# A change to a kernel

A Trainium2 kernel in raw Bass. Each change is traced through the code before it is run; then its result is given, and at the end why.

## The inputs

From the reference program:

~~~python
kernel_name = 'mk_seq_postln_d2_jaxref_r8_4fcd9f'
~~~

The reference program's inputs, by name, type and shape:

~~~text
L0_attn_x: float32 [4, 512, 128]
L0_attn_W_qkv: float32 [384, 128]
L0_attn_W_out: float32 [128, 128]
L0_ffn_shared_w1: float32 [512, 128]
L0_ffn_shared_w2: float32 [128, 512]
L0_ffn_experts_w1: float32 [8, 512, 128]
L0_ffn_experts_w2: float32 [8, 128, 512]
L0_ffn_gate_w: float32 [8, 128]
L1_attn_norm_w: float32 [128]
L1_attn_W_in: float32 [128, 512]
L1_attn_conv_w: float32 [256, 1, 4]
L1_attn_W_x: float32 [256, 96]
L1_attn_W_dt: float32 [64, 256]
L1_attn_b_dt: float32 [256]
L1_attn_A_log: float32 [256, 16]
L1_attn_D_param: float32 [256]
L1_attn_W_out: float32 [256, 128]
L1_ffn_w_router: float32 [128, 8]
L1_ffn_w_gate: float32 [8, 128, 512]
L1_ffn_w_up: float32 [8, 128, 512]
L1_ffn_w_down: float32 [8, 512, 128]
L1_ffn_ws_gate: float32 [128, 512]
L1_ffn_ws_up: float32 [128, 512]
L1_ffn_ws_down: float32 [512, 128]
~~~

## The kernel

This version passes the check below. Parts that the changes do not touch are left out, as marked.

~~~python
import numpy as np
import concourse.bass as bass
from concourse import mybir
from contextlib import ExitStack, contextmanager
F32 = mybir.dt.float32
BF16 = mybir.dt.bfloat16
I32 = mybir.dt.int32
U32 = mybir.dt.uint32
ALU = mybir.AluOpType
ACT = mybir.ActivationFunctionType
AXX = mybir.AxisListType.X
ds = bass.ds
P = 128
D = 128
NB = 4
S = 512
QT = S // P
T = NB * S
NT = T // P
NE = 8
HID = 512
HB = HID // P
ROUTED = (2 * T + NE * (P - 1)) // P
SLOTS = NT + ROUTED
ROWS = ROUTED * P
CLEAR = 3
XW = D + 2
BACK = 4 * T
# ... lines 29 to 34 left out
LN_EPS = 1e-5
RMS_EPS = 1e-6
SCALE = float(D) ** -0.5
NEVER = -3.0e38
class Steps:
    def __init__(self, eng, sem):
        self.eng, self.sem, self.n, self.marks = eng, sem, 0, 0
    def mark(self, ins):
        ins.then_inc(self.sem, 1)
        self.n = self.n + 1
        self.marks += 1
    def link(self, ins):
        self.mark(ins)
        self.eng.wait_ge(self.sem, self.n)
    @contextmanager
    def loop(self, lo, hi, per):
        base, before = self.n, self.marks
        with self.eng.Fori(0, hi - lo) as i:
# ... lines 53 to 58 left out
        self.sem, self.base = sem, base
    def at(self, n):
        return self.sem, n + self.base
def build(nc, a, out):
    ctx = ExitStack()
    with ctx:
# ... lines 65 to 69 left out
        xn_rows = nc.dram_tensor("xn_rows", (T, D), F32).ap()
        y_shared = nc.dram_tensor("y_shared", (T, D), F32).ap()
        y_choice = nc.dram_tensor("y_choice", (2 * T, D), F32).ap()
# ... lines 73 to 75 left out
        before = sb("before", [P, P])
        wq = sb("wq", [P, D]); wk = sb("wk", [P, D]); wv = sb("wv", [P, D]); woT = sb("woT", [P, D])
        wqk = sb("wqk", [P, D]); wvo = sb("wvo", [P, D])
        gate = [sb(f"gate{l}", [P, NE]) for l in range(2)]
        w1 = sb("w1", [P, (NE + 1) * HID])
# ... lines 81 to 94 left out
        w_out = sb("w_out", [P, EH, D])
        diag = sb("diag", [P, EH * KC, P])
        sel = sb("sel", [3 * BC, BC * P], BF16)
        normed = sb("normed", [P, QT, D])
        normT = sb("normT", [P, S])
        pre = sb("pre", [P, QT, D])
# ... lines 101 to 104 left out
        half = sb("half", [P, NT])
        eps = sb("eps", [P, 2, NT])
        logits = sb("logits", [P, NT, NE])
        rank8 = sb("rank8", [P, NE]); rank8i = sb("rank8i", [P, NE], I32)
        slot_row = sb("slot_row", [P, ROUTED]); slot_rowi = sb("slot_rowi", [P, ROUTED], I32)
# ... lines 110 to 115 left out
        gates = [sb(f"gates{k}", [P, NT]) for k in range(2)]
# ... lines 117 to 121 left out
        slot_ef = sb("slot_ef", [P, ROUTED])
        slot_m = sb("slot_m", [P, SLOTS])
        token = sb("token", [P, NT]); tokeni = sb("tokeni", [P, NT], I32)
        dest = sb("dest", [P, SLOTS], U32); choice = sb("choice", [P, SLOTS])
        slot_e = sb("slot_e", [P, SLOTS], I32)
        xin = [sb(f"xin{k}", [P, XW]) for k in range(4)]
        xT = [sb(f"xT{k}", [P, P]) for k in range(2)]
        wide = sb("wide", [P, 8 * HID])
        th, ga, hs, hT = ([wide[:, (2 * j + k) * HID:(2 * j + k + 1) * HID] for k in range(2)] for j in range(4))
        yout = [sb(f"yout{k}", [P, D]) for k in range(4)]
        work = sb("work", [P, 12 * 1024])
        def area(at, *shape):
            n = int(np.prod(shape))
            v = work[:, at:at + n]
            if len(shape) == 2:
                v = v.rearrange("p (a b) -> p a b", a=shape[0])
            return v
        past = area(11792, ROUTED, NE)
        xb = area(0, QT, D)
        xbT = area(512, S)
        qmT = area(1024, S)
        v_all = area(1536, T)
        probs = area(3584, QT, S)
# ... lines 145 to 153 stand in the diff
        u1 = area(4352, EH, S); u2 = area(5376, EH, S); u3 = area(6400, EH, S)
        delta = area(7424, EH, S); du = area(8448, EH, S)
        ssq = area(12032, NT); rms = area(12032 + NT, NT)
        res = area(9472, S)
        dA = [area(9984 + 1024 * k, EH, S) for k in range(2)]
        st, hc = ([wide[:, (2 * j + k) * EH * S:(2 * j + k + 1) * EH * S].rearrange("p (h t) -> p h t", h=EH)
                   for k in range(2)] for j in range(2))
        def halves_in(w, at):
            return w[:, at:at + EH * S].rearrange("p (h t) -> p h t", h=EH)
        dbu = [halves_in(w1, k * EH * S) for k in range(2)]
        yg = halves_in(w1, 2 * EH * S); one_w = halves_in(w1, 3 * EH * S)
        cc = [w2[:, k * S:(k + 1) * S] for k in range(2)]
        dts = w2[0:DTR, 2 * S:3 * S]
        hc += [halves_in(w2, (4 + k * EH) * S) for k in range(2)]
        d_diag = [wq, wk]
        hi = sb("hi", [3 * BC, S], BF16); mid = sb("mid", [3 * BC, S], BF16)
        parts = sb("parts", [3 * BC, S], BF16)
        ps = ctx.enter_context(nc.psum_tensor("ps", [P, 8, 512], F32))
        def bank(k, n=512):
            return ps[:, k, 0:n]
        def tile_of(ap, t):
            return ap[:, ds(t * D, D)]
        def x_tile(t):
            return x_all[:, ds(t * XW, D)]
        def x_seq(b):
            return x_all[:, ds(b * QT * XW, QT * XW)].rearrange("p (q w) -> p q w", w=XW)[:, :, 0:D]
        def tiles(ap):
            return ap.rearrange("p (q d) -> p q d", d=D)
        def layers(name, per_layer):
            s = sem(name)
            return [Share(s, l * per_layer) for l in range(2)]
# ... lines 185 to 187 left out
        zero_set = sem("zero_set"); xs_zeroed = sem("xs_zeroed")
        consts = sem("consts"); diag_set = sem("diag_set")
        w_ps = sem("w_ps"); w_set = sem("w_set")
        pool_step = sem("pool_step"); dve_step = sem("dve_step"); act_step = sem("act_step")
# ... lines 192 to 195 left out
        stats_set = layers("stats_set", NB); rstd_set = layers("rstd_set", NB)
        normed_set = layers("normed_set", NB); kept = layers("kept", NB)
        xs_stored = layers("xs_stored", 16 * NB)
        nT_ps = layers("nT_ps", NB); nT_set = layers("nT_set", NB)
        logit_ps = layers("logit_ps", NB); logits_set = layers("logits_set", NB)
        mask_set = layers("mask_set", 1); count_ps = layers("count_ps", 1)
        counts_taken = layers("counts_taken", 1)
        gap_set = layers("gap_set", 1); egap_set = layers("egap_set", 1)
        rows_set = layers("rows_set", 2); scattered = layers("scattered", 16 * 2 * NT)
        xin_loaded_ = [layers(f"xin_loaded{k}", 16 * fills(k)) for k in range(4)]
        xin_loaded = [[r[l] for r in xin_loaded_] for l in range(2)]
        x_ps = layers("x_ps", SLOTS); xT_set = layers("xT_set", SLOTS)
        h_ps = layers("h_ps", SLOTS); th_set = layers("th_set", SLOTS)
        hs_set = layers("hs_set", SLOTS); hT_ps = layers("hT_ps", SLOTS)
        hT_set = layers("hT_set", SLOTS); y_ps = layers("y_ps", SLOTS)
        yout_set = layers("yout_set", SLOTS)
        ys_stored_ = [layers(f"ys_stored{k}", 16 * NT // 4) for k in range(4)]
        ys_sent_ = [layers(f"ys_sent{k}", 16 * (fills(k) - NT // 4)) for k in range(4)]
        ys_sent = [[r[l] for r in ys_sent_] for l in range(2)]
        ys_stored = [[r[l] for r in ys_stored_] for l in range(2)]
# ... lines 216 to 223 stand in the diff
        conv_ps = sem("conv_ps"); conv_th = sem("conv_th"); z_th = sem("z_th"); xa_set = sem("xa_set")
        zs_set = sem("zs_set"); dtl_ps = sem("dtl_ps"); bc_ps = sem("bc_ps"); dts_set = sem("dts_set"); hi_set = sem("hi_set")
        parts_set = sem("parts_set"); dl_ps = sem("dl_ps"); soft_abs = sem("soft_abs"); soft_exp = sem("soft_exp")
        soft_ln = sem("soft_ln"); soft_fix = sem("soft_fix"); du_set = sem("du_set"); delta_set = sem("delta_set")
        b_ps = sem("b_ps"); c_ps = sem("c_ps"); dA_set = sem("dA_set"); cc_set = sem("cc_set")
        dbu_set = sem("dbu_set"); st_set = sem("st_set"); hc_set = sem("hc_set"); y_sum = sem("y_sum")
        yg_set = sem("yg_set"); o_ps = sem("o_ps"); o_added = sem("o_added")
        block = ctx.enter_context(nc.Block())
        LOOP_LO = NT + 4 + 1
        LOOP_TRIPS = (SLOTS - 2 - LOOP_LO) // 4
        COUNT_STEP, EGAP_STEP = -1, 1
        def slot_steps(loop, step):
            for i in range(-2, LOOP_LO):
                step(0, i)
            with loop as m:
                for k in range(4):
                    step(m, LOOP_LO + k)
# ... lines 241 to 246 stand in the diff
        def wait_pos(eng, s, value):
            if isinstance(value, int) and value <= 0:
                return
            eng.wait_ge(*s.at(value))
        @block.sync
        def _(sp):
            def load_seq(b):
                if not isinstance(b, int):
                    sp.wait_ge(xbT_ps, b)
                sp.dma_start(xb, a["x"][ds(b * S, S), :].rearrange("(q p) d -> p q d", p=P)).then_inc(xb_loaded, 16)
            def load_weights(done, *pairs):
                for dst, name in pairs:
                    sp.dma_start(dst[:], a[name]).then_inc(done, 16)
            load_seq(0)
            load_weights(ld_att, (wq, "wq"), (wk, "wk"), (wv, "wv"), (woT, "woT"))
            load_weights(ld_gate, (gate[0], "gate0"), (gate[1], "gate1"))
            sp.dma_start(x_all[:].rearrange("p (t w) -> p t w", w=XW)[:, :, 0:D],
                         a["x"].rearrange("(t p) d -> p t d", p=P)).then_inc(ld_x, 16)
            with sp.Fori(1, NB) as b:
                load_seq(b)
            load_weights(ld_ss, (norm_w, "norm_w"), (w_in, "w_in"), (conv, "conv"), (w_dtl, "w_dtl"), (w_bc3, "w_bc3"),
                         (w_dt, "w_dt"), (b_dt, "b_dt"), (a_log, "a_log"), (d_par, "d_par"), (w_out, "w_out"))
            def moe(l):
                def keep_rows(b):
                    sp.wait_ge(*normed_set[l].at(b + 1))
                    sp.dma_start(xn_rows[ds(b * S, S), :].rearrange("(q p) d -> p q d", p=P),
# ... lines 273 to 277 left out
                def load_own(i, k):
                    load(i, k, xn_rows[ds(i * P, P), :], D)
                def load_routed(i, k):
                    load(i, k, xs[l][ds((i - NT) * P, P), :], XW)
                with sp.Fori(0, NB - 1) as b:
# ... lines 283 to 288 left out
                with sp.Fori(0, (NT - 4) // 4) as m:
# ... lines 290 to 292 left out
                trips = ROUTED // 4
                with sp.Fori(0, trips) as m:
# ... lines 295 to 301 left out
                for b in range(NB):
                    if b >= 2:
                        sp.wait_ge(*gathered[l][b % 2].at(b // 2 * 48))
                    for dst, src in ((shared, y_shared[b * S:(b + 1) * S, :]), (y_k[0], y_choice[b * S:(b + 1) * S, :]),
                                     (y_k[1], y_choice[T + b * S:T + (b + 1) * S, :])):
                        sp.dma_start(tiles(dst[:, b * S:(b + 1) * S]), src.rearrange("(q p) d -> p q d", p=P))\
                            .then_inc(gathered[l][b % 2].sem, 16)
# ... lines 309 to 311 left out
            with sp.Fori(0, NB) as b:
                sp.wait_ge(*layer_out[1].at(b + 1))
                sp.dma_start(out[ds(b * S, S), :].rearrange("(q p) d -> p q d", p=P),
                             x_seq(b)).then_inc(out_stored, 16)
            sp.wait_ge(out_stored, 16 * NB)
        @block.tensor
        def _(pe):
# ... lines 319 to 346 left out
            def attend(b, first, final):
# ... lines 348 to 353 left out
                def turn(q):
                    pe.wait_ge(probs_set, b * QT + (q + 1))
                    if q > 0 or not first:
# ... lines 357 to 360 left out
                def context(q):
                    pe.wait_ge(pT_set, b * QT + (q + 1))
                    if q == 0 and not first:
                        pe.wait_ge(ctx_added, b)
                    for k in range(QT):
                        last = mm_(ps[:, 4, q * P:(q + 1) * P], pT[q % 2][:, k * P:(k + 1) * P],
                                   tile_of(v_all, b * QT + k), start=(k == 0), stop=(k == QT - 1))
# ... lines 368 to 373 left out
                if not first:
# ... lines 375 to 378 left out
            with pe.Fori(1, NB - 1) as b:
# ... lines 380 to 382 left out
            def moe(l):
                wa, wb, wc = ((w1, None, w2), (wg, wu, wd))[l]
# ... lines 385 to 394 left out
                def expert_of(i, k):
# ... lines 396 to 400 left out
                    if k not in expert:
                        expert[k] = pe.value_load(slot_e[0:1, ds(i, 1)], min_val=0, max_val=NE * HID)
                    return expert[k]
                def step(m, k):
# ... lines 405 to 410 left out
                    if valid(x):
# ... lines 412 to 414 left out
                        tr(bank(0, P), xin[q][:, 0:D], ident[:, :]).then_inc(x_ps[l].sem, 1)
                    if valid(h):
# ... lines 417 to 420 left out
                        last = mm_(bank(hbank[0] + p), xT[p][:, :], wa[:, ds(e, HID)], start=True, stop=True)
                        if wb is not None:
                            last = mm_(bank(hbank[1] + p), xT[p][:, :], wb[:, ds(e, HID)], start=True, stop=True)
# ... lines 424 to 433 left out
                    if valid(y):
# ... lines 435 to 438 left out
                        for j in range(HB):
                            last = mm_(bank(1, D), hT[p][:, j * P:(j + 1) * P], wc[:, ds(e + j * D, D)],
                                       start=(j == 0), stop=(j == HB - 1))
                        last.then_inc(y_ps[l].sem, 1)
                slot_steps(pe.Fori(0, LOOP_TRIPS), step)
# ... lines 444 to 457 left out
            def convolve(x, h, taps):
                if taps[0] == 0:
                    pe.wait_ge(xi_set, x * EH + (h + 1))
                for k in taps:
                    last = mm_(bank(5 - h), diag[:, h * KC + k, :], xi[:, h, k:k + S], start=(k == 0), stop=(k == KC - 1))
# ... lines 463 to 566 left out
            with pe.Fori(1, NB - 1) as b:
# ... lines 568 to 577 left out
        def _(act):
            A = nc.scalar.activation
            steps = Steps(act, act_step)
            def cp(dst, src, **kw):
                return A(dst, src, ACT.Copy, **kw)
# ... lines 583 to 589 left out
            def values(b):
                act.wait_ge(v_ps, b + 1)
                cp(v_all[:, ds(b * S, S)], bank(6)).then_inc(v_set, 1)
# ... lines 593 to 595 left out
            def attend(b, first, final):
                def soften(q):
                    act.wait_ge(nmax_set, b * QT + (q + 1))
                    A(probs[:, q, :], bank(q), ACT.Exp, bias=nmx[:, q:q + 1], scale=SCALE,
                      accum_out=rs[:, q:q + 1]).then_inc(probs_set, 1)
# ... lines 601 to 610 left out
                if not first:
# ... lines 612 to 615 left out
            act.dma_start(w1[:], a["w1"]).then_inc(ld_f0, 16)
            with act.Fori(1, NB - 1) as b:
# ... lines 618 to 621 left out
            def moe(l):
                def exp_gaps():
                    act.wait_ge(*gap_set[l].at(1))
                    A(egap[:, :], gap[:, :], ACT.Exp).then_inc(egap_set[l].sem, 1)
                    if l:
                        act.wait_ge(*gap_set[l].at(2))
                        A(sc[:, :, :], l2[:, :, :], ACT.Exp).then_inc(egap_set[l].sem, 1)
                def step(m, k):
# ... lines 630 to 632 left out
                        exp_gaps()
                    if valid(h):
                        p = (k + 1) % 2
                        act.wait_ge(*h_ps[l].at(h + 1))
                        wait_pos(act, hs_set[l], h - 1)
                        A(th[p], bank(4 + p), ACT.Tanh, scale=0.5).then_inc(th_set[l].sem, 1)
                    if valid(t):
                        p = k % 2
                        act.wait_ge(*hT_ps[l].at(t + 1))
                        wait_pos(act, y_ps[l], t - 1)
                        cp(hT[p], bank(2 + p)).then_inc(hT_set[l].sem, 1)
                    if valid(y):
                        q = (k - 1) % 4
                        act.wait_ge(*y_ps[l].at(y + 1))
                        if isinstance(y, int) and y < NT + 4:
                            wait_pos(act, ys_stored[l][q], y // 4 * 16)
                        else:
                            wait_pos(act, ys_sent[l][q], (m + ((k - 1) // 4 - NT // 4)) * 16)
                        A(yout[q][:, :], bank(1, D), ACT.Copy, scale=0.5).then_inc(yout_set[l].sem, 1)
                        if isinstance(y, int) and y < NT:
# ... lines 653 to 667 stand in the diff
            def scale_rows(x):
                for q in range(QT):
                    last = A(xn[:, q, :], x_tile(x * QT + q), ACT.Copy, scale=rms[:, ds(x * QT + q, 1)])
                last.then_inc(xn_set, 1)
            def take_xnT(x):
                act.wait_ge(xn_ps, x + 1)
                A(xnT, bank(5), ACT.Copy, scale=norm_w[:, 0:1]).then_inc(xnT_set, 1)
            def take_xi(x):
                for h in range(EH):
                    act.wait_ge(xi_ps, x * EH + (h + 1))
                    cp(xi[:, h, KC - 1:KC - 1 + S], bank(5 - h)).then_inc(xi_set, 1)
            def tanh_conv(x, h):
                act.wait_ge(conv_ps, x * EH + (h + 1))
                A(u1[:, h, :], bank(5 - h), ACT.Tanh).then_inc(conv_th, 1)
            def take_dt_low(x):
                act.wait_ge(dtl_ps, x + 1)
                cp(dts, ps[0:DTR, 5, :]).then_inc(dts_set, 1)
            def soft_parts(x):
                act.wait_ge(dl_ps, x + 1)
                act.wait_ge(xa_set, x * EH + EH)
                for h in range(EH):
                    steps.mark(A(u1[:, h, :], bank(4 + h), ACT.Abs, bias=b_dt[:, h:h + 1]))
                for h in range(EH):
                    last = A(u3[:, h, :], bank(4 + h), ACT.Relu, bias=b_dt[:, h:h + 1])
                last.then_inc(soft_abs, 1)
                act.wait_ge(act_step, steps.n)
                A(u2, u1, ACT.Exp, scale=-1.0).then_inc(soft_exp, 1)
# ... lines 695 to 697 left out
            def soft_log(x):
                act.wait_ge(soft_exp, x + 1)
                A(u1, u2, ACT.Ln, bias=1.0).then_inc(soft_ln, 1)
            def tanh_z(b):
                for h in range(EH):
                    act.wait_ge(z_ps, b * EH + (h + 1))
                    A(u2[:, h, :], bank(3 + h), ACT.Tanh, scale=0.5).then_inc(z_th, 1)
            def keep(b):
                act.wait_ge(*normed_set[1].at(b + 1))
                cp(x_seq(b), normed[:, :, :]).then_inc(kept[1].sem, 1)
            def decay(n, j):
                if not isinstance(n, int) or n >= 2:
                    act.wait_ge(st_set, n - 1)
                for h in range(EH):
                    lo = 1 if h else 0
                    last = A(dA[j % 2][:, h, lo:S], delta[:, h, lo:S], ACT.Exp, scale=a_neg[:, j + h * NS:j + h * NS + 1])
# ... lines 714 to 719 left out
            def states(b, after, before):
                act.wait_ge(delta_set, b + 1)
                decay(b * NS, 0)
                for j in range(NS):
# ... lines 724 to 729 left out
                        tanh_z(b)
                    if after:
                        if j == 7:
                            keep(b - 1)
                        if j == 8:
                            router(1, b - 1, 3)
                    if before:
                        if j == 1:
                            take_xnT(b + 1)
                        if j == 3:
                            take_xi(b + 1)
                        if j == 5:
                            tanh_conv(b + 1, 0)
                        if j == 7:
                            tanh_conv(b + 1, 1)
                        if j == 9:
                            take_dt_low(b + 1)
                        if j == 10:
                            soft_parts(b + 1)
                        if j == 12:
# ... lines 750 to 765 stand in the diff
            states(NB - 1, True, False)
            router(1, NB - 1, 3)
            keep(NB - 1)
            moe(1)
        @block.vector
        def _(dve):
            V = nc.vector
            steps = Steps(dve, dve_step)
            link = steps.link
            def take_qm(b):
                dve.wait_ge(qm_ps, b + 1)
                V.tensor_copy(qmT, bank(5)).then_inc(qmT_set, 1)
            def take_logits(l, b, k=6):
                dve.wait_ge(*logit_ps[l].at(b + 1))
                V.tensor_copy(logits[:].rearrange("p t e -> p (t e)")[:, ds(b * QT * NE, QT * NE)],
                              ps[:, k, 0:QT * NE]).then_inc(logits_set[l].sem, 1)
            def norm_stats(done):
                for q in range(QT):
                    steps.mark(V.bn_stats(stats[:, q, :], pre[:, q, :]))
                dve.wait_ge(dve_step, steps.n)
                V.tensor_copy(stats_n[:, :], stats[:, :, 0])
                for q in range(QT - 1):
                    V.bn_aggr(mv[:, q, :], stats[:, q, :])
                done(V.bn_aggr(mv[:, QT - 1, :], stats[:, QT - 1, :]))
            NORM_STEPS = QT
            def norm_apply(l, b):
                dve.wait_ge(*rstd_set[l].at(b + 1))
                for q in range(QT):
                    last = V.tensor_scalar(normed[:, q, :], pre[:, q, :], mv[:, q, 0:1], rstd[:, q:q + 1],
                                           ALU.subtract, ALU.mult)
# ... lines 796 to 799 left out
            def attend_norm(b):
                dve.wait_ge(ctx_ps, b * QT + QT)
                for q in range(QT):
                    last = V.scalar_tensor_tensor(out=pre[:, q, :], in0=ps[:, 4, q * P:(q + 1) * P],
                                                  scalar=rinv[:, q:q + 1], in1=x_tile(b * QT + q),
                                                  op0=ALU.mult, op1=ALU.add)
# ... lines 806 to 810 left out
            def attend(b, first, final):
                for q in range(QT):
                    dve.wait_ge(scores_ps, b * QT + (q + 1))
                    link(V.reduce_max(mx[:, q:q + 1], bank(q), AXX))
                    V.tensor_scalar(nmx[:, q:q + 1], mx[:, q:q + 1], -SCALE, None, ALU.mult).then_inc(nmax_set, 1)
                if not final:
                    take_qm(b + 1)
                if not first:
# ... lines 819 to 822 left out
                link(V.reciprocal(rinv, rs))
# ... lines 824 to 826 left out
            with steps.loop(1, NB - 1, QT + 1 + ATT_NORM) as b:
# ... lines 828 to 838 left out
            link(V.tensor_scalar(token[:, :], token[:, :], -1.0 / T, float(BACK // T), ALU.mult, ALU.add))
            x_words = x_all[:].rearrange("p (t w) -> p t w", w=XW)[:, :, D:XW]
            def moe(l):
# ... lines 842 to 846 left out
                def routing():
                    dve.wait_ge(*logits_set[l].at(NB))
                    src = logits
                    for k in range(2):
                        link(V.reduce_max(mm[k][:, :], src[:, :, :], AXX))
                        link(V.tensor_tensor(eq[:, :, :], src[:, :, :], over_e(mm[k][:, :]), ALU.is_equal))
                        link(V.tensor_tensor(sc[:, :, :], eq[:, :, :], over_t(rank8[:, :]), ALU.mult))
                        link(V.reduce_max(ms[k][:, :], sc[:, :, :], AXX))
                        link(V.tensor_tensor(oh[k][:, :, :], sc[:, :, :], over_e(ms[k][:, :]), ALU.is_equal))
                        if k == 0:
                            link(V.scalar_tensor_tensor(out=l2[:, :, :].rearrange("p t e -> p (t e)"),
                                                        in0=oh[0][:, :, :].rearrange("p t e -> p (t e)"), scalar=NEVER,
                                                        in1=logits[:, :, :].rearrange("p t e -> p (t e)"),
                                                        op0=ALU.mult, op1=ALU.add))
                            src = l2
                        yield
                    V.tensor_tensor(mask[:, :, :], oh[0][:, :, :], oh[1][:, :, :], ALU.add).then_inc(mask_set[l].sem, 1)
# ... lines 864 to 874 left out
                    link(V.tensor_tensor_scan(incl[:, :, :].rearrange(flat), carry[:, :, :].rearrange(flat),
                                              tot[:, :, :].rearrange(flat), 0.0, ALU.mult, ALU.add))
                    link(V.tensor_scalar(cnt_i[:, :], incl[:, :, NT - 1], float(P - 1), None, ALU.add))
                    link(V.tensor_scalar(cnt_i[:, :], cnt_i[:, :], 7, None, ALU.arith_shift_right))
                    yield
                    link(V.tensor_scalar(cnt[:, :], cnt_i[:, :], float(P), None, ALU.mult))
                    link(V.tensor_tensor_scan(ends[:, :], ones[:, 0:NE], cnt[:, :], 0.0, ALU.mult, ALU.add))
                    link(V.tensor_tensor(offs[:, :], ends[:, :], cnt[:, :], ALU.subtract))
                    link(V.tensor_tensor(incl[:, :, :], incl[:, :, :], tot[:, :, :], ALU.subtract))
                    link(V.tensor_tensor(pos[:, :, :], incl[:, :, :].rearrange("p e t -> p t e"),
                                         pos[:, :, :], ALU.add))
                    yield
                    link(V.tensor_tensor(pos[:, :, :], pos[:, :, :], over_t(offs[:, :]), ALU.add))
                    V.tensor_copy(x_words[:, :, 0], token[:, :])
                    V.tensor_copy(x_words[:, :, 1], ms[0][:, :])
                    for k in range(2):
                        link(V.tensor_tensor(posk[:, :, :], pos[:, :, :], oh[k][:, :, :], ALU.mult))
# ... lines 892 to 897 left out
                    shp = [P, ROUTED, NE]
# ... lines 899 to 901 left out
                    V.tensor_scalar(slot_m[:, NT:SLOTS], slot_ef[:, :], -1.0, float(NE), ALU.mult, ALU.add)
                    V.tensor_scalar(slot_e[:, NT:SLOTS], slot_ef[:, :], float(NE - 1), float(HID),
                                    ALU.min, ALU.mult).then_inc(rows_set[l].sem, 1)
                    yield
                    dve.wait_ge(*egap_set[l].at(1))
                    if l:
                        dve.wait_ge(*egap_set[l].at(2))
                        link(V.reduce_sum(zsum[:, :], sc[:, :, :], AXX))
                        link(V.tensor_scalar(zsum[:, :], zsum[:, :], 1e-8, 1.0, ALU.mult, ALU.add))
                        link(V.tensor_tensor(den[:, :], zsum[:, :], egap[:, :], ALU.add))
                    else:
                        link(V.tensor_scalar(den[:, :], egap[:, :], 1.0, None, ALU.add))
                    link(V.reciprocal(gates[0][:, :], den[:, :]))
                    link(V.tensor_tensor(gates[1][:, :], gates[0][:, :], egap[:, :], ALU.mult))
                    yield
                route = routing()
                def step(m, k):
# ... lines 919 to 923 left out
                    if valid(x) and (not isinstance(x, int) or x >= NT):
                        q = (k + 2) % 4
                        dve.wait_ge(*xin_loaded[l][q].at((m + (k + 2) // 4 + 1) * 16))
                        link(V.scalar_tensor_tensor(out=choice[:, ds(x, 1)], in0=xin[q][:, D + 1:XW],
                                                    scalar=slot_m[:, ds(x, 1)], in1=xin[q][:, D:D + 1],
                                                    op0=ALU.is_equal, op1=ALU.add))
                        V.tensor_scalar(dest[:, ds(x, 1)], choice[:, ds(x, 1)], -float(T), float(BACK + T),
                                        ALU.mult, ALU.add)
                    if valid(x):
                        p = k % 2
                        dve.wait_ge(*x_ps[l].at(x + 1))
                        wait_pos(dve, h_ps[l], x - 1)
                        V.tensor_copy(xT[p][:, :], bank(0, P)).then_inc(xT_set[l].sem, 1)
                    if valid(h):
                        p = (k + 1) % 2
                        dve.wait_ge(*th_set[l].at(h + 1))
                        wait_pos(dve, hT_ps[l], h - 1)
                        if l:
                            link(V.scalar_tensor_tensor(out=ga[p], in0=th[p], scalar=1.0, in1=bank(4 + p),
                                                        op0=ALU.add, op1=ALU.mult))
                            V.tensor_tensor(hs[p], ga[p], bank(6 + p), ALU.mult).then_inc(hs_set[l].sem, 1)
                        else:
# ... lines 946 to 981 stand in the diff
            V.memset(dA[1][:, 1, 0:1], 0.0).then_inc(a_set, 1)
            def activate(x, h):
                dve.wait_ge(conv_th, x * EH + (h + 1))
                V.scalar_tensor_tensor(out=xa[:, h, :], in0=u1[:, h, :], scalar=1.0, in1=bank(5 - h),
                                       op0=ALU.add, op1=ALU.mult).then_inc(xa_set, 1)
            def one_plus(x):
                dve.wait_ge(soft_exp, x + 1)
                V.tensor_scalar(one_w, u2, 1.0, -1.0, ALU.add, ALU.add).then_inc(fix_mid, 1)
            def split_bc(x):
                dve.wait_ge(hi_set, x + 1)
                link(V.tensor_tensor(res[0:3 * BC, :], ps[0:3 * BC, 3, :], hi[:, :], ALU.subtract))
                link(V.tensor_copy(mid[:, :], res[0:3 * BC, :]))
            def soft_sum(x):
                dve.wait_ge(soft_ln, x + 1)
                link(V.tensor_tensor(u3, u3, u1, ALU.add))
            def hand_over(x):
                if not isinstance(x, int) or x > 0:
                    dve.wait_ge(c_ps, x * NS)
                V.tensor_copy(parts[0:BC, :], hi[0:BC, :])
                V.tensor_copy(parts[BC:2 * BC, :], mid[BC:2 * BC, :])
# ... lines 1002 to 1006 left out
                V.tensor_tensor(delta, u3, u2, ALU.add).then_inc(delta_set, 1)
            def weigh_input(x):
                dve.wait_ge(delta_set, x + 1)
                link(V.tensor_tensor(du, delta, xa, ALU.mult))
            def activate_z(b):
                if not isinstance(b, int) or b > 0:
                    dve.wait_ge(yg_set, b)
                for h in range(EH):
                    dve.wait_ge(z_th, b * EH + (h + 1))
                    V.scalar_tensor_tensor(out=zs[:, h, :], in0=u2[:, h, :], scalar=1.0, in1=bank(3 + h),
                                           op0=ALU.add, op1=ALU.mult).then_inc(zs_set, 1)
            def gate_sum(b):
                dve.wait_ge(y_sum, b * NS + NS)
                dve.wait_ge(zs_set, b * EH + EH)
                V.scalar_tensor_tensor(out=yg, in0=ps[:, 6:8, :], scalar=0.5, in1=zs,
                                       op0=ALU.mult, op1=ALU.mult).then_inc(yg_set, 1)
            def add_residual(b):
                dve.wait_ge(o_ps, b + 1)
                V.scalar_tensor_tensor(out=pre[:, :, :], in0=x_seq(b), scalar=2.0,
                                       in1=tiles(bank(3)), op0=ALU.mult, op1=ALU.add).then_inc(o_added, 1)
                dve.wait_ge(o_added, b + 1)
                norm_stats(lambda ins: ins.then_inc(stats_set[1].sem, 1))
            def state(n, j, between):
# ... lines 1030 to 1032 left out
                V.tensor_tensor(dbu[j % 2], du, bank(j % 2).unsqueeze(1).to_broadcast([P, EH, S]), ALU.mult)\
# ... lines 1034 to 1039 left out
                V.tensor_tensor_scan(st[j % 2].rearrange("p h t -> p (h t)"),
                                     dA[j % 2].rearrange("p h t -> p (h t)"),
                                     dbu[j % 2].rearrange("p h t -> p (h t)"), 0.0,
                                     ALU.mult, ALU.add).then_inc(st_set, 1)
            def states(b, after, before):
                for j in range(NS):
# ... lines 1046 to 1050 left out
                                add_residual(b - 1)
                            if j == 6:
                                if not isinstance(b, int) or b > 1:
                                    reuse(1, b - 2)
                                norm_apply(1, b - 1)
                            if j == 10:
                                take_logits(1, b - 1, 3)
                        if j == 2:
                            activate_z(b)
                        if before:
                            if j in (7, 9):
                                activate(b + 1, (j - 7) // 2)
                            if j == 12:
                                one_plus(b + 1)
                            if j == 13:
                                split_bc(b + 1)
                            if j == 14:
                                soft_sum(b + 1)
                            if j == 15:
                                hand_over(b + 1)
# ... lines 1071 to 1078 stand in the diff
            hand_over(0)
            weigh_input(0)
            states(0, False, True)
            states(1, True, True)
            with steps.loop(2, NB - 1, NORM_STEPS + 4) as b:
                states(b, True, True)
            states(NB - 1, True, False)
            gate_sum(NB - 1)
            add_residual(NB - 1)
            reuse(1, NB - 2)
            norm_apply(1, NB - 1)
            take_logits(1, NB - 1, 3)
            moe(1)
        @block.gpsimd
        def _(pool):
            G = nc.gpsimd
            steps = Steps(pool, pool_step)
            link = steps.link
            link(G.memset(ident[:, :], 0.0))
            G.affine_select(out=ident[:, :], in_=ident[:, :], compare_op=ALU.not_equal, fill=1.0, base=0,
                            pattern=[[-1, P]], channel_multiplier=1).then_inc(consts, 1)
            G.memset(ones[:, :], 1.0).then_inc(consts, 1)
            pool.wait_ge(consts, 2)
            G.affine_select(out=before[:, :], in_=ones[:, :], compare_op=ALU.is_gt, fill=0.0, base=0,
                            pattern=[[1, P]], channel_multiplier=-1).then_inc(consts, 1)
            link(G.memset(half[:, :], -0.5))
            link(G.memset(eps[:, 0, :], LN_EPS))
            G.memset(eps[:, 1, :], RMS_EPS).then_inc(consts, 1)
            G.memset(zero, 0.0).then_inc(zero_set, 1)
            sel3 = sel[:].rearrange("r (j m) -> r j m", m=P)
            link(G.memset(sel[:], 0.0))
            for g in range(2):
                link(G.affine_select(out=sel3, in_=sel3, compare_op=ALU.not_equal, fill=1.0,
                                     base=-g * BC, pattern=[[-1, BC], [0, P]], channel_multiplier=1))
            G.affine_select(out=sel3, in_=sel3, compare_op=ALU.not_equal, fill=1.0,
                            base=-2 * BC, pattern=[[-1, BC], [0, P]], channel_multiplier=1).then_inc(consts, 1)
            G.iota(rank8i[:, :], pattern=[[-1, NE]], base=NE, channel_multiplier=0).then_inc(consts, 1)
            G.iota(tokeni[:, :], pattern=[[P, NT]], base=0, channel_multiplier=1).then_inc(consts, 1)
            G.iota(slot_rowi[:, :], pattern=[[P, ROUTED]], base=0, channel_multiplier=0).then_inc(consts, 1)
            def diagonals():
                pool.wait_ge(ld_ss, 160)
                link(G.tensor_scalar(conv[:, :, :], conv[:, :, :], 0.5, None, ALU.mult))
                for h in range(EH):
                    for k in range(KC):
                        G.tensor_scalar(diag[:, h * KC + k, :], ident[:, :], conv[:, h, k:k + 1], None, ALU.mult)\
                            .then_inc(diag_set, 1)
                    G.tensor_scalar(d_diag[h][:, :], ident[:, :], d_par[:, h:h + 1], None, ALU.mult)\
                        .then_inc(diag_set, 1)
            def inverse_std(l, b):
                pool.wait_ge(*stats_set[l].at(b + 1))
                link(G.tensor_tensor(mv[:, :, 1], mv[:, :, 1], eps[:, 0, 0:QT], ALU.add))
                G.tensor_tensor(rstd[:, :], mv[:, :, 1], half[:, 0:QT], ALU.pow).then_inc(rstd_set[l].sem, 1)
            def clear_rows(l, lo, hi):
                pool.dma_start(xs[l].rearrange("(p c) w -> p (c w)", p=P)[:, lo * XW:hi * XW],
                               zero[:, lo * XW:hi * XW]).then_inc(xs_zeroed, 16)
            def norm_attention():
                def one(b):
                    inverse_std(0, b)
                    pool.wait_ge(*normed_set[0].at(b + 1))
                    G.tensor_copy(x_seq(b), normed[:, :, :]).then_inc(kept[0].sem, 1)
                one(0)
                pool.wait_ge(zero_set, 1)
# ... lines 1141 to 1151 stand in the diff
                pool.wait_ge(soft_ln, x + 1)
                G.tensor_tensor(u2, u2, one_w, ALU.subtract).then_inc(soft_fix, 1)
            def states(b, after, before):
                for j in range(NS):
                    n = b * NS + j
                    pool.wait_ge(st_set, n + 1)
                    pool.wait_ge(cc_set, n + 1)
                    if not isinstance(n, int) or n >= 4:
                        pool.wait_ge(y_sum, n - 3)
                    G.tensor_tensor(hc[j % 4], st[j % 2],
                                    cc[j % 2].unsqueeze(1).to_broadcast([P, EH, S]), ALU.mult).then_inc(hc_set, 1)
                    if j == 4 and after:
                        inverse_std(1, b - 1)
# ... lines 1165 to 1172 stand in the diff
                states(NB - 1, True, False)
                inverse_std(1, NB - 1)
            def moe(l):
                pool.wait_ge(*rows_set[l].at(1))
                pool.wait_ge(*kept[l].at(NB))
                pool.wait_ge(xs_zeroed, 16 * (1 + l * ROUTED // CLEAR))
                for t in range(NT):
                    for k in range(2):
                        G.indirect_dma_start(out=xs[l], out_offset=bass.IndirectOffsetOnAxis(ap=rows[k][:, t:t + 1], axis=0),
                                             in_=x_all[:, t * XW:(t + 1) * XW], in_offset=None).then_inc(scattered[l].sem, 16)
                if l == 0:
                    diagonals()
                for y in range(NT, SLOTS):
                    if l == 0 and (y - NT) % CLEAR == 0:
                        clear_rows(1, y - NT, y - NT + CLEAR)
                    pool.wait_ge(*yout_set[l].at(y + 1))
                    G.indirect_dma_start(out=y_choice, out_offset=bass.IndirectOffsetOnAxis(ap=dest[:, y:y + 1], axis=0),
                                         in_=yout[y % 4][:, :], in_offset=None, bounds_check=2 * T - 1,
                                         oob_is_err=False).then_inc(ys_sent[l][y % 4].sem, 16)
            norm_attention()
# ... lines 1193 to 1195 left out
def kernel(**inputs):
# ... lines 1197 to 1199 left out
    put = {"x": a["L0_attn_x"].reshape(T, D)}
    qkv = a["L0_attn_W_qkv"].reshape(D, 3, D)
    put["wq"], put["wk"], put["wv"] = qkv[:, 0], qkv[:, 1], qkv[:, 2]
    put["woT"] = a["L0_attn_W_out"].T
    up = lambda w, shared: np.concatenate([w, shared[None]]).transpose(1, 0, 2).reshape(D, -1)
    down = lambda w, shared: (np.concatenate([w, shared[None]]).reshape(NE + 1, HB, P, D)
                              .transpose(2, 0, 1, 3).reshape(P, -1))
    put["gate0"] = a["L0_ffn_gate_w"].T
    put["w1"] = up(a["L0_ffn_experts_w1"].transpose(0, 2, 1), a["L0_ffn_shared_w1"].T)
    put["w2"] = down(a["L0_ffn_experts_w2"].transpose(0, 2, 1), a["L0_ffn_shared_w2"].T)
# ... lines 1210 to 1229 left out
    out = nc.dram_tensor("out", (T, D), F32, kind="ExternalOutput").ap()
    build(nc, args, out)
    r = run_bass_kernel_spmd(nc, [{f"in_{k}": v for k, v in put.items()}], core_ids=[0])
    return r.results[0]["out"].reshape(NB, S, D)
~~~

## The check

Each version is built for the chip and then run in the instruction-level simulator with its race detector on. The run must end, and the outputs must be finite and agree with the reference within bounds. A version can fail by a data race, a semaphore race, a deadlock, NaN or inf, wrong values, a read of memory that it has not written, or a refusal by the build. The simulator fills memory that was never written with NaN and refuses most reads of bytes that still belong to an earlier tile.

## Change 1, to the kernel above

~~~diff
--- before.py
+++ after.py
@@ -145,9 +145,10 @@
         pT = [area(5632 + 512 * k, S) for k in range(2)]
         mx = area(6656, QT); nmx = area(6660, QT); rs = area(6664, QT); rinv = area(6668, QT)
         zero = area(6720, ROUTED * XW)
-        shared = area(0, T)
-        y_k = [area(2048 + 2048 * k, T) for k in range(2)]
-        all_stats = area(6144, NT, 6); all_mv = area(6240, NT, 2); srt = area(6272, NT); inv = area(6288, NT)
+        shared = wide[:, 0:T]
+        y_k = [w1[:, k * T:(k + 1) * T] for k in range(2)]
+        all_stats, all_mv, srt, inv = (wide[:, T + at:T + at + NT * n] for at, n in ((0, 6), (96, 2), (128, 1), (144, 1)))
+        all_stats = all_stats.rearrange("p (t s) -> p t s", s=6); all_mv = all_mv.rearrange("p (t s) -> p t s", s=2)
         xn = area(0, QT, D); xnT = area(512, S)
         xi = area(1024, EH, S + KC - 1)
         xa = area(2304, EH, S); zs = area(3328, EH, S)
@@ -216,8 +217,8 @@
         gathered_ = [layers(f"gathered{k}", NB // 2 * 48) for k in range(2)]
         gathered = [[r[l] for r in gathered_] for l in range(2)]
         rms_mid = sem("rms_mid"); fix_mid = sem("fix_mid")
-        var_set = layers("var_set", 1)
-        std_set = layers("std_set", 1); layer_out = layers("layer_out", NB)
+        var_set = layers("var_set", 2)
+        std_set = layers("std_set", 2); layer_out = layers("layer_out", NB)
         out_stored = sem("out_stored")
         a_set = sem("a_set"); ssq_set = sem("ssq_set"); rms_set = sem("rms_set"); xn_set = sem("xn_set")
         xn_ps = sem("xn_ps"); xnT_set = sem("xnT_set"); xi_ps = sem("xi_ps"); z_ps = sem("z_ps"); xi_set = sem("xi_set")
@@ -241,6 +242,7 @@
             for i in range(LOOP_LO + 4 * LOOP_TRIPS, SLOTS + 1):
                 step(0, i)
         before_ps, tiles_ps = (ps[:, 0, P + k * NT * NE:P + (k + 1) * NT * NE] for k in range(2))
+        GROUPS = (((0, 1), (1, NB)), ((0, NB // 2), (NB // 2, NB)))
         def valid(i, n=SLOTS):
             return not isinstance(i, int) or 0 <= i < n
         ROUTE_STEPS = 9
@@ -653,15 +655,19 @@
                             act.wait_ge(*yout_set[l].at(y + 1))
                             act.dma_start(y_shared[y * P:(y + 1) * P, :], yout[q][:, :]).then_inc(ys_stored[l][q].sem, 16)
                 slot_steps(act.Fori(0, LOOP_TRIPS), step)
-                act.wait_ge(*var_set[l].at(1))
-                A(srt, all_mv[:, :, 1], ACT.Sqrt).then_inc(std_set[l].sem, 1)
-                if l == 0:
-                    with act.Fori(0, NB) as b:
-                        act.wait_ge(*layer_out[0].at(b + 1))
-                        for q in range(QT):
-                            last = A(tile_of(y_k[1], b * QT + q), x_tile(b * QT + q), ACT.Square, scale=D ** -0.5,
-                                     accum_out=ssq[:, ds(b * QT + q, 1)])
-                        last.then_inc(ssq_set, 1)
+                if l:
+                    for g in range(2):
+                        deviate(l, g)
+            def deviate(l, g):
+                first, end = GROUPS[l][g]
+                act.wait_ge(*var_set[l].at(g + 1))
+                A(srt[:, first * QT:end * QT], all_mv[:, first * QT:end * QT, 1], ACT.Sqrt).then_inc(std_set[l].sem, 1)
+            def squares(b):
+                act.wait_ge(*layer_out[0].at(b + 1))
+                for q in range(QT):
+                    last = A(tile_of(shared, b * QT + q), x_tile(b * QT + q), ACT.Square, scale=D ** -0.5,
+                             accum_out=ssq[:, b * QT + q:b * QT + q + 1])
+                last.then_inc(ssq_set, 1)
             moe(0)
             act.wait_ge(ld_ss, 160)
             A(a_neg[:, :], a_log[:, :], ACT.Exp).then_inc(a_set, 1)
@@ -750,16 +756,22 @@
                             take_hi(b + 1)
                         if j == 12:
                             soft_log(b + 1)
+            deviate(0, 0)
+            squares(0)
             act.wait_ge(rms_set, 1)
             scale_rows(0)
             take_xnT(0)
             take_xi(0)
+            deviate(0, 1)
             for h in range(EH):
                 tanh_conv(0, h)
             take_dt_low(0)
             soft_parts(0)
             soft_log(0)
             take_hi(0)
+            for b in range(1, NB):
+                squares(b)
+            act.wait_ge(rms_set, 2)
             states(0, False, True)
             with steps.loop(1, NB - 1, EH) as b:
                 states(b, True, True)
@@ -946,36 +958,49 @@
                             V.scalar_tensor_tensor(out=hs[p], in0=th[p], scalar=1.0, in1=bank(4 + p),
                                                    op0=ALU.add, op1=ALU.mult).then_inc(hs_set[l].sem, 1)
                 slot_steps(steps.loop(0, LOOP_TRIPS, 4 * l + 4), step)
-                for b in range(NB):
-                    own = [tile_of(shared, b * QT + q) for q in range(QT)]
-                    dve.wait_ge(*gathered[l][b % 2].at((b // 2 + 1) * 48))
-                    link(V.tensor_tensor(tiles(shared[:, b * S:(b + 1) * S]), x_seq(b),
-                                         tiles(shared[:, b * S:(b + 1) * S]), ALU.add))
-                    for k in range(2):
-                        for q in range(QT):
-                            t = b * QT + q
-                            steps.mark(V.scalar_tensor_tensor(out=own[q], in0=tile_of(y_k[k], t),
-                                                              scalar=gates[k][:, t:t + 1], in1=own[q],
-                                                              op0=ALU.mult, op1=ALU.add))
-                        dve.wait_ge(dve_step, steps.n)
+                if l:
+                    for b in range(NB):
+                        combine(l, b)
+                        if b == NB // 2 - 1:
+                            variances(l, 0)
+                        if b == NB // 2:
+                            norm_group(l, 0)
+                    variances(l, 1)
+                    norm_group(l, 1)
+            def combine(l, b):
+                own = [tile_of(shared, b * QT + q) for q in range(QT)]
+                dve.wait_ge(*gathered[l][b % 2].at((b // 2 + 1) * 48))
+                link(V.tensor_tensor(tiles(shared[:, b * S:(b + 1) * S]), x_seq(b),
+                                     tiles(shared[:, b * S:(b + 1) * S]), ALU.add))
+                for k in range(2):
                     for q in range(QT):
-                        steps.mark(V.bn_stats(all_stats[:, b * QT + q, :], own[q]))
+                        t = b * QT + q
+                        steps.mark(V.scalar_tensor_tensor(out=own[q], in0=tile_of(y_k[k], t), scalar=gates[k][:, t:t + 1],
+                                                          in1=own[q], op0=ALU.mult, op1=ALU.add))
                     dve.wait_ge(dve_step, steps.n)
-                    for t in range(b * QT, b * QT + QT):
-                        steps.mark(V.bn_aggr(all_mv[:, t, :], all_stats[:, t, :]))
+                for q in range(QT):
+                    steps.mark(V.bn_stats(all_stats[:, b * QT + q, :], own[q]))
                 dve.wait_ge(dve_step, steps.n)
-                V.tensor_scalar(all_mv[:, :, 1], all_mv[:, :, 1], LN_EPS, None, ALU.add).then_inc(var_set[l].sem, 1)
-                dve.wait_ge(*std_set[l].at(1))
-                link(V.reciprocal(inv, srt))
-                for b in range(NB):
+                for t in range(b * QT, b * QT + QT):
+                    steps.mark(V.bn_aggr(all_mv[:, t, :], all_stats[:, t, :]))
+            def variances(l, g):
+                first, end = GROUPS[l][g]
+                dve.wait_ge(dve_step, steps.n)
+                v = all_mv[:, first * QT:end * QT, 1]
+                V.tensor_scalar(v, v, LN_EPS, None, ALU.add).then_inc(var_set[l].sem, 1)
+            def norm_group(l, g):
+                first, end = GROUPS[l][g]
+                dve.wait_ge(*std_set[l].at(g + 1))
+                link(V.reciprocal(inv[:, first * QT:end * QT], srt[:, first * QT:end * QT]))
+                for b in range(first, end):
                     for t in range(b * QT, b * QT + QT):
                         last = V.tensor_scalar(x_tile(t), tile_of(shared, t), all_mv[:, t, 0:1], inv[:, t:t + 1],
                                                ALU.subtract, ALU.mult)
                     last.then_inc(layer_out[l].sem, 1)
             moe(0)
             reuse(0, NB - 1)
-            dve.wait_ge(*layer_out[0].at(NB))
             dve.wait_ge(a_set, 1)
+            dve.wait_ge(xs_zeroed, 16 * (1 + ROUTED // CLEAR))
             link(V.tensor_scalar(a_neg[:, :], a_neg[:, :], -1.0, None, ALU.mult))
             link(V.memset(xi[:, :, 0:KC - 1], 0.0))
             link(V.memset(dA[0][:, 1, 0:1], 0.0))
@@ -1071,8 +1096,15 @@
                     state(b * NS + j, j, between)
                 if before:
                     weigh_input(b + 1)
+            combine(0, 0)
+            variances(0, 0)
+            norm_group(0, 0)
+            for b in range(1, NB):
+                combine(0, b)
+            variances(0, 1)
             for h in range(EH):
                 activate(0, h)
+            norm_group(0, 1)
             one_plus(0)
             split_bc(0)
             soft_sum(0)
@@ -1141,11 +1173,13 @@
                 clear_rows(0, 0, ROUTED)
                 with steps.loop(1, NB, 1) as b:
                     one(b)
-            def inverse_rms():
-                pool.wait_ge(ssq_set, NB)
-                G.tensor_tensor(ssq, ssq, eps[:, 1, :], ALU.add).then_inc(rms_mid, 1)
-                pool.wait_ge(rms_mid, 1)
-                G.tensor_tensor(rms, ssq, half[:, :], ALU.pow).then_inc(rms_set, 1)
+            def inverse_rms(g):
+                first, end = GROUPS[0][g]
+                own = slice(first * QT, end * QT)
+                pool.wait_ge(ssq_set, end)
+                G.tensor_tensor(ssq[:, own], ssq[:, own], eps[:, 1, own], ALU.add).then_inc(rms_mid, 1)
+                pool.wait_ge(rms_mid, g + 1)
+                G.tensor_tensor(rms[:, own], ssq[:, own], half[:, own], ALU.pow).then_inc(rms_set, 1)
             def lost_part(x):
                 pool.wait_ge(soft_exp, x + 1)
                 pool.wait_ge(fix_mid, x + 1)
@@ -1165,8 +1199,9 @@
                     if j == 13 and before:
                         lost_part(b + 1)
             def state_space():
-                inverse_rms()
+                inverse_rms(0)
                 lost_part(0)
+                inverse_rms(1)
                 states(0, False, True)
                 with steps.loop(1, NB - 1, 1) as b:
                     states(b, True, True)
~~~

### Trace

1. The diff, in order.
- Areas: `shared` goes to wide 0..2048 and `y_k` to w1 0..2048 and 2048..4096. `all_stats`, `all_mv`, `srt`, `inv` go to wide 2048..2208.
- Semaphores: `var_set` and `std_set` get 2 per layer.
- `GROUPS`: layer 0 splits the sequences as (0,1),(1,4), layer 1 as (0,2),(2,4).
- Act: `deviate` and `squares` leave `moe`. `squares` dumps its main output into `shared`. The layer 0 calls are spread through the state-space prologue.
- DVE: `combine`, `variances`, `norm_group`. The wait on `layer_out[0].at(NB)` goes, and a wait on `xs_zeroed` comes in.
- DVE prologue: combine(0,0), norm of group 0, combines 1..3, both activates, then norm of group 1.
- Pool: `inverse_rms(g)` on slices, with `lost_part(0)` between the two groups.

2. Sizes. T = 2048 and NT = 16. `wide` has 8*512 = 4096 columns, and the last new one ends at 2048+144+16 = 2208. The offsets 0, 96, 128, 144 match widths 96, 32, 16, 16, so nothing overlaps. `w1` has 9*512 = 4608 columns and 4096 are used. No tensor is added.

3. Can the gather DMAs land in `wide` or `w1` while experts still use them? `shared` covers th (0..1024) and ga (1024..2048); the statistics cover part of hs[0] (2048..2560). In the loop `for b in range(NB)` the SP issues all three loads with no wait of its own for b < 2, so any wait for stored results stands before the loop, in omitted lines. The y_choice rows need every routed store. Such a store follows `pool.wait_ge(*yout_set[l].at(y + 1))`, which follows `y_ps`. That follows hT, hs, th and both matmuls of the slot, so expert reads of w1 and wide end before the loads. The exact waits are not printed, but the y_choice reads are unchanged and rest on the same ones.

4. Does a later tenant of those bytes collide in layer 0? st[0], st[1] take wide 0..2048 and hc[0] takes 2048..3072. `one_w` is w1 3072..4096, dbu 0..2048, yg 2048..3072. DVE writes `one_w` after `variances(0, 1)`, whose `dve.wait_ge(dve_step, steps.n)` covers every marked read of y_k. st comes after `dA_set`, which Act gives after `act.wait_ge(rms_set, 2)`. That needs ssq_set 4, hence layer_out 4 and all four `squares`. Both the last reads of `shared` and the junk writes into it therefore precede st. hc[0] follows st_set, so inv and all_mv are finished too. Layer 1 gathers only after its own experts, long after the state space.

5. `squares(b)` overwrites `shared` tiles of b. Their last reader is the normalising `tensor_scalar`; the fourth one carries `last.then_inc(layer_out[l].sem, 1)`, and the Trainium skill's PSUM page states that the Vector queue is strict FIFO. Act waits for b+1. Meanwhile combine(0,1..3) touches tiles 4..15, while squares(0) writes tiles 0..3. Disjoint.

6. The work area now becomes state-space storage earlier. `zero` spans 6720..11790 (39*130 = 5070), and pool's layer 1 clears still read it during moe(0). New users of that range: the memsets of dA (9984 up), u3 (6400..7424), res, delta, du. DVE waits for `16 * (1 + ROUTED // CLEAR)` = 224. Supply: one clear for layer 0, and y-NT = 0,3,...,36 give 13, so 14*16 = 224. It is the full total, as the DMA page of the Trainium skill requires. Act's u3 comes after `xa_set`, from DVE behind that wait. Pool issues every clear by the end of moe(0) without needing this later DVE work. This suspicion is met by a line that was added for it.

7. The lower work bytes: xn 0..512, xnT, xi 1024.., xa, zs, u1, u2. The old `shared` and `y_k` lay there and are gone; attention's uses ended before the experts. `past` ends at 12104 and overlaps ssq at 12032, but it is routing data of DVE, and Act writes ssq only after `layer_out`. The memset of xi's first KC-1 columns is linked before combine(0,0), hence before layer_out 1, rms_set 1 and `take_xi(0)`; PE sees it through xi_set.

8. Is there a cycle in the prologue? Values by hand:
- DVE: a_set 1 comes from Act after moe(0). combine(0,0), var_set 1.
- Act: deviate(0,0) gives std_set 1. DVE norms b=0, layer_out 1. Act squares(0), ssq_set 1.
- Pool: inverse_rms(0) gives rms_mid 1, rms_set 1. Act runs scale_rows(0), take_xnT, take_xi.
- DVE meanwhile: combines 1, 2, 3, var_set 2, then waits for conv_th.
- Act: deviate(0,1) gives std_set 2 before the tanh_conv calls, which need only xi_set and PE. DVE activates twice, then norms group 1: layer_out 4.
- Act: soft_parts needs xa_set 2, already given. soft_log and take_hi follow. DVE one_plus gives fix_mid 1; pool lost_part(0) proceeds.
- Act: squares 1..3, ssq_set 4. Pool inverse_rms(1) gives rms_mid 2, rms_set 2. Act enters states(0).
DVE's `hand_over` needs soft_fix from lost_part, which stands before inverse_rms(1). No edge points back. PE's prologue is left out; its printed handshakes keep their order.

9. Semaphore values. With per_layer 2, `at(g + 1)` in layer 1 means 3 and 4. Each increment is by one engine: var_set by DVE, std_set by Act, one per group. rms_mid and rms_set are Pool's alone. a_set takes Act's increment first, since DVE's own follows its wait for 1. No wait can be met by the wrong party.

10. In-place slices. Pool updates ssq 0..4 while Act may fill 4..16 later; the bytes are disjoint. In layer 1, variances(1,0) covers tiles 0..7, and while Act takes the root of those, combine(1,2) writes tiles 8..11. norm_group(1,0) waits for std_set, and `link` covers the reciprocal. `variances` waits on all bn_aggr marks before the add, so means and variances are both complete. All 16 tiles of all_mv are written before being read: group 0 is 0..3 or 0..7, group 1 the rest.

11. The removed wait on `layer_out[0].at(NB)`: what leaned on it? DVE's own read of x_seq in `add_residual` comes after states(0), behind dA_set, which implies layer_out 4. Act's scale_rows for x ≥ 1 reads rms 4..16 and x tiles after `rms_set, 2`. The normalising writes to x_all must follow the scatters that read it; routed rows are loaded from `xs`, so those scatters precede the gathers, through SP waits that are left out.

12. Operand legality and names. The Sqrt input is a stepped view in SBUF, as before with fewer tiles. Pool's operands stay in SBUF. `deviate`, `squares`, `combine`, `norm_group` are defined before `moe(0)` is called, and no counted mark moved into or out of a `steps.loop`.

13. Weighing. No fault was found. The riskiest access is the early reuse of `zero`'s bytes, closed by `dve.wait_ge(xs_zeroed, 16 * (1 + ROUTED // CLEAR))`; next is the junk of `squares` in `shared`, closed by `act.wait_ge(rms_set, 2)`. What remains open lies in omitted PE and SP lines. The forecast is a pass.

Verdict before the run: it passes the check (chance of passing: 83 in 100).

### Result

The version passed the check.

## Why change 1 passed

A near version failed with a data race:

~~~text
RaceCondition: Single-core race (core 0)
WRITE(work) without proper synchronization with prior op READ(work) that updates xs_zeroed to 224, but this WRITE only waited on xs_zeroed >= 208. The prior op is SDMA packets on SWDGE queue 0 (qPoolDynamic) engines 0,1,2,3,4,5,6,7,8,9,10,11,12,13,14,15 (#81 on engine 0).
Prior Instruction I-6853 :  PL DMACopy out=[dt.float32@xs1_set+4680:[[5070, 128], [1, 390]]] in=[dt.float32@work_set+11400:[[12288, 128], [1, 390]]] queue=qPoolDynamic mode=Copy oob_is_err=True cce_op=AluOpType.bypass single_packet=False ant_dge_precooked=False  update:S[xs_zeroed]+=16
[cut]
~~~

From that version to this one:

~~~diff
--- before.py
+++ after.py
@@ -1001,4 +1001,5 @@
             reuse(0, NB - 1)
             dve.wait_ge(a_set, 1)
+            dve.wait_ge(xs_zeroed, 16 * (1 + ROUTED // CLEAR))
             link(V.tensor_scalar(a_neg[:, :], a_neg[:, :], -1.0, None, ALU.mult))
             link(V.memset(xi[:, :, 0:KC - 1], 0.0))
~~~

It holds although DVE now initialises state-space storage before `combine(0, 0)`, so ahead of the `gathered` wait that used to precede it. `zero` spans work columns 6720..11790, and the layer 1 clears still read it by DMA. `dA[1]` starts at 11008, so `V.memset(dA[1][:, 1, 0:1], 0.0)` writes column 11520.

The near version lacked `dve.wait_ge(xs_zeroed, 16 * (1 + ROUTED // CLEAR))`. Its message names a read at work+11400 of 390 columns: 6720 + 36*130, the thirteenth layer 1 clear, whose increment brings `xs_zeroed` to 224. The write was ordered only behind 208. The write is not printed; likely it is that memset, the first one inside 11400..11790.

The added line waits for 16*14 = 224, all clears including the layer 0 one. The rule is in the message and on the DMA page: only the full count says that a DMA has finished.

In the earlier kernel the memset stood after the combines. Their `gathered` waits likely followed scatters issued behind the last clear on the Pool queue, and the DMA page says that, within one queue of one SDMA engine, a later descriptor's completion implies that earlier ones have finished reading. The SP lines for that are left out.

On a chip. No chip run of this version is shown, and a pass in the simulator leaves that open.

The trace in hindsight. Step 6 decided it: it took `zero` as 6720..11790, listed the `dA` memsets among the new writers, recounted 13 + 1 clears to 224, and named the added wait. The near run confirms that this very line is needed. Step 3 rested on left-out SP waits, step 8 partly on left-out PE and `hand_over` lines, step 11 on SP waits again; the pass settles those doubts for the checker only.

To carry over. When a write to reused SBUF is moved ahead of waits that used to precede it, list the DMAs still reading those columns and check for a wait on their full semaphore count, counting every issue, the last included.
